# A change to a kernel

A Trainium2 kernel in raw Bass. Each change is traced through the code before it is run; then its result is given, and at the end why.

## The inputs

From the reference program:

~~~python
kernel_name = 'mk_seq_postln_d1_jaxref_r8_99d7b2'
~~~

The reference program's inputs, by name, type and shape:

~~~text
L0_attn_x: float32 [32, 256, 128]
L0_attn_qkv_w: float32 [384, 128]
L0_attn_qkv_b: float32 [384]
L0_attn_proj_w: float32 [128, 128]
L0_attn_proj_b: float32 [128]
L0_ffn_ln1_w: float32 [128]
L0_ffn_c_attn_w: float32 [128, 384]
L0_ffn_c_proj_w: float32 [128, 128]
L0_ffn_ln2_w: float32 [128]
L0_ffn_router_w: float32 [128, 8]
L0_ffn_w1: float32 [128, 2048]
L0_ffn_w2: float32 [2048, 128]
~~~

## The kernel

This version passes the check below. Parts that the changes do not touch are left out, as marked.

~~~python
import numpy as np
import concourse.bass as bass
from concourse import mybir
from contextlib import ExitStack
C = 128
SEQ, T = 32, 256
H, HD = 16, 8
E, F = 8, 256
P = 128
QUADS, J = 4, 4
PAIR = 2 * T
PAIRS = SEQ * T // PAIR
TILES = PAIR // P
NF = E * F // P
DATA = 3 * 32
ROWS = DATA + H
MSCALE = 64.0
# ... lines 18 to 20 left out
SCALE = HD ** -0.5
class Ring:
    def __init__(self, slots, base):
        self.slots, self.base, self.used = slots, base, 0
    def next(self):
# ... lines 26 to 31 stand in the diff
    def __call__(self, per, k):
        return self.i * per + (self.off * per + k + 1)
    def raw(self, per, k):
# ... lines 35 to 83 stand in the diff
    ALU, ACT, AX = mybir.AluOpType, mybir.ActivationFunctionType, mybir.AxisListType
    x_v = x.rearrange("(n t p) c -> n p t c", t=TILES, p=P)
    out_v = out.rearrange("(n t p) c -> n p t c", t=TILES, p=P)
    ctx = ExitStack()
    with ctx:
        def sb(name, shape, dt=f32):
            return ctx.enter_context(nc.sbuf_tensor(name, shape, dt))
        def sem(name):
            return ctx.enter_context(nc.semaphore(name))
        hid = sb("hid", [P, NF, PAIR])
# ... lines 94 to 102 left out
        projs = {"A": sb("proj_as", [P, C]), "B": sb("proj_bs", [P, C])}
# ... lines 104 to 106 left out
        lnw = {"B": sb("ln1s", [P, 1]), "M": sb("ln2s", [P, 1])}
# ... lines 108 to 111 left out
        epsc = sb("epsc", [P, TILES])
        halfc = sb("halfc", [P, TILES])
        order = sb("order", [P, TILES, E])
        L = {}
        for s in "AB":
            L[s] = dict(
# ... lines 118 to 125 left out
                u=sb(f"u{s}", [P, QUADS, T]),
                rec=sb(f"rec{s}", [P, 2, H]),
                o=sb(f"o{s}", [P, TILES, C]),
                scratch=nc.dram_tensor(f"scratch{s}", [2, 2, P, PAIR], f16, kind="Internal").ap(),
            )
            L[s]["ot"] = L[s]["o"][:, :, :].rearrange("p t c -> p (t c)")
# ... lines 132 to 138 stand in the diff
        x12 = sb("x12", [P, TILES, C])
        zm = sb("zm", [P, TILES, C])
        xsm = sb("xsm", [P, 2, PAIR], f16)
        tmp = sb("tmp", [P, 2, 4, C])
        part = sb("part", [P, 2, C])
        half = sb("half", [P, C])
# ... lines 145 to 147 left out
        mv = {k: sb(f"mv{k}", [P, TILES, 2]) for k in ("a", "b", "m", "o")}
        ve = {k: sb(f"ve{k}", [P, TILES]) for k in ("a", "b", "m", "o")}
        rstd = {k: sb(f"rstd{k}", [P, TILES]) for k in ("a", "b", "m", "o")}
        lg = sb("lg", [P, TILES, E])
# ... lines 152 to 161 left out
        gate = sb("gate", [P, TILES, E])
        d_ps = [ctx.enter_context(nc.psum_tensor(f"d_ps{i}", [P, 512], f32)) for i in range(2)]
        a_ps = [ctx.enter_context(nc.psum_tensor(f"a_ps{i}", [P, 1024], f32)) for i in range(2)]
        u_ps = {s: ctx.enter_context(nc.psum_tensor(f"u_ps{s}", [P, 2, T], f32)) for s in "AB"}
        loaded = sem("loaded")
        rows_set = sem("rows_set")
        wait_carried = sem("wait_carried")
        consts = sem("consts")
        zeroed = sem("zeroed")
        split_w = sem("split_w")
# ... lines 172 to 201 stand in the diff
        masked = csem("masked")
# ... lines 203 to 229 stand in the diff
            def end(self):
                for s, k in self.k.items():
# ... lines 232 to 240 stand in the diff
                if hi - lo == 1:
                    turn(lo)
# ... lines 243 to 250 stand in the diff
            for dst, src in ((wa_f, w_a), (bcol[:, :], b_cols), (wb_f, w_b),
                             (idf[:, :], ident), (ropes[:, :, :], rope), (bv[:, :], bv_row.partition_broadcast(P)),
                             (pb[:, :], pb_row.partition_broadcast(P)), (projs["A"][:, :], proj_a),
                             (masks[:, :], mask), (lnw["B"][:, :], ln1), (projs["B"][:, :], proj_b),
                             (lnw["M"][:, :], ln2), (rt_f, router), (w1_f, w1),
                             (w2s[:, :, :], w2)):
                sp.dma_start(dst, src).then_inc(loaded, 16)
# ... lines 258 to 274 stand in the diff
                    q_src, k_src = B["scratch"][0], B["scratch"][1]
                    for c, h in ((0, 0), (1, 0), (2, 1)):
                        sp.dma_start(B["qp"][32 * c:32 * c + 32, :, :],
                                     q_src[h].rearrange("(q r) n -> r q n", q=QUADS)).then_inc(Z["packed"], 16)
                    for c, h in ((0, 0), (1, 1), (2, 0)):
                        for j in range(J):
                            r = 32 * c + HD * j
                            sp.dma_start(B["kz"][r:r + HD, :, j, :],
# ... lines 283 to 305 stand in the diff
                pool.memset(order[:, :, e:e + 1], float(E - e))
            pool.memset(L["A"]["v"][:, :, :, :], 0.0).then_inc(consts, 1)
            pool.memset(L["B"]["v"][:, :, :, :], 0.0).then_inc(consts, 1)
            pool.wait_ge(consts, 4)
            for s in "AB":
# ... lines 311 to 336 stand in the diff
                    rsqrt("b")
                if (s, step) == ("M", "ln"):
                    rsqrt("m")
# ... lines 340 to 351 stand in the diff
                                       base=0, channel_multiplier=-1).then_inc(masked, 1)
# ... lines 353 to 359 stand in the diff
                    tm = tmp[:, n % 2]
                    pool.tensor_tensor(part[:, :, :], tm[:, 0:2, :], tm[:, 2:4, :], ALU.add).then_inc(pool_link["M"], 1)
                    pool.wait_ge(pool_link["M"], now.link("M"))
                    pool.tensor_tensor(half[:, :], part[:, 0, :], part[:, 1, :], ALU.add).then_inc(pool_link["M"], 1)
# ... lines 364 to 377 stand in the diff
                    slot, count = now.a.next()
                    n = 8 * b + u
                    act.wait_ge(a_full, count)
                    act.wait_ge(Z["pv_done"], t(16, n))
                    if s == "B" and u % 2:
# ... lines 383 to 396 stand in the diff
                    act.wait_ge(gate_done, t(1, 0))
                    act.activation(ed[:, :], diff[:, :], ACT.Exp).then_inc(ed_done, 1)
                if step == "up":
                    c, = args
# ... lines 401 to 415 stand in the diff
            pe.wait_ge(split_w, 8)
            def three(dst, wide, moving):
                for n, (a, b) in enumerate(((0, 0), (1, 0), (0, 1))):
                    last = pe.matmul(dst, wide(a), moving(b), start=n == 0, stop=n == 2)
                return last
            def turned(now, src):
                slot, count = now.d.next()
                pe.wait_ge(d_free, count)
# ... lines 424 to 431 stand in the diff
                        turned(now, xin)
                    else:
                        pe.wait_ge(z_done[s], t(1, 1))
# ... lines 435 to 441 stand in the diff
                        pe.wait_ge(d_free, count)
                        three(d_ps[slot][:, :], lambda a: w[:, a, g, :], lambda b: xs[:, b, :]).then_inc(d_full, 1)
                    slot, count = now.d.next()
                    pe.wait_ge(d_free, count)
# ... lines 446 to 448 left out
                    last.then_inc(d_full, 1)
                if step == "max":
                    b, q = args
                    B = L[s]
                    if b == 0 and q == 0:
                        pe.wait_ge(S[s]["packed"], t(PACKS, PACKS))
                    for qt in range(2):
# ... lines 456 to 464 left out
                        for h in range(2):
                            slot, count = now.d.next()
                            pe.wait_ge(d_free, count)
                            last = pe.matmul(d_ps[slot][:, :], wide, B["kz"][0:DATA, q, 2 * h:2 * h + 2, b * T:(b + 1) * T],
                                             start=True, stop=s == "A")
                            if s == "B":
                                last = pe.matmul(d_ps[slot][:, :].rearrange("p (j n) -> p j n", j=2)[:, :, P:T], big[:, :],
                                                 masks[:, :].unsqueeze(1).to_broadcast([P, 2, P]), start=False, stop=True)
# ... lines 473 to 479 stand in the diff
                        last = pe.transpose(d_ps[slot][0:H, qt * P:(qt + 1) * P], L[s]["mx"][:, b, qt, :], idf[:, :])
                    last.then_inc(d_full, 1)
                if step == "exp":
                    b, u = args
                    B = L[s]
                    q, kt = u // 2, u % 2
                    if u == 0:
                        pe.wait_ge(S[s]["mrows"][b], t(64, 64))
                    slot, count = now.a.next()
                    pe.wait_ge(a_free, count)
                    first = P if s == "B" and kt else 0
                    n = T - first
                    for j in range(J):
                        last = pe.matmul(a_ps[slot][:, j * n:(j + 1) * n], B["kz"][0:ROWS, q, j, b * T + kt * P:b * T + (kt + 1) * P],
                                         B["qp"][0:ROWS, q, b * T + first:(b + 1) * T], start=True, stop=True)
                    last.then_inc(a_full, 1)
                if step == "pv":
                    b, u = args
# ... lines 498 to 505 stand in the diff
                    for j in range(J):
                        last = pe.matmul(u_ps[s][32 * j:32 * j + 32, q % 2, first:T], B["v"][:, 2 * b + kt, J * q + j, :],
                                         B["pt"][:, u % 4, j, first:T], start=kt == 0, stop=kt == 1)
                    last.then_inc(Z["pv_done"], 1)
                if step == "ut":
                    b, qt = args
                    pe.wait_ge(S[s]["u_done"], t(4, 2 * b + 2))
                    slot, count = now.d.next()
                    pe.wait_ge(d_free, count)
                    for q in range(QUADS):
# ... lines 516 to 525 stand in the diff
                        last = pe.matmul(d_ps[slot][:, i * P:(i + 1) * P], L[s]["ot"][:, i * P:(i + 1) * P], projs[s][:, :],
# ... lines 527 to 533 stand in the diff
                        last = three(d_ps[slot][:, i * E:(i + 1) * E], lambda a: xsm[:, a, i * P:(i + 1) * P], lambda b: rts[:, b, :])
                    last.then_inc(d_full, 1)
                if step == "up":
                    c, = args
                    slot, count = now.a.next()
                    pe.wait_ge(a_free, count)
                    for k in range(2):
                        f = 2 * c + k
                        last = three(a_ps[slot][:, k * PAIR:(k + 1) * PAIR], lambda a: w1s[:, a, f * P:(f + 1) * P], lambda b: xsm[:, b, :])
                    last.then_inc(a_full, 1)
# ... lines 544 to 550 stand in the diff
                        for k in range(2):
                            f = 2 * (4 * g + e) + k
                            last = pe.matmul(d_ps[slot][:, e * C:(e + 1) * C], hid[:, f, tile * P:(tile + 1) * P], w2s[:, f, :],
                                             start=k == 0, stop=k == 1)
                    last.then_inc(d_full, 1)
            walk(pe, do)
        @block.vector
        def _(dve):
# ... lines 559 to 563 left out
            for f, hl in ((wa_f, lambda h: wa[:, h, :, :]), (wb_f, lambda h: wb[:, h, :, :]),
# ... lines 565 to 568 left out
                dve.tensor_tensor(hl(1), f, hl(0), ALU.subtract).then_inc(split_w, 1)
                k += 1
            dve.wait_ge(consts, 7)
            def ring(now):
# ... lines 573 to 586 stand in the diff
                    last.then_inc(stats_done[k], 1)
                def normalised(k, dst, src, done):
                    dve.wait_ge(rstd_done[k], t(1, 1))
                    for i in range(TILES):
                        last = dve.tensor_scalar(dst[:, i, :], src[:, i, :], mv[k][:, i, 0:1], rstd[k][:, i:i + 1], ALU.subtract, ALU.mult)
                    last.then_inc(done, 1)
# ... lines 593 to 631 stand in the diff
                    v = L[s]["v"]
                    for i in range(TILES):
                        src = ps[:, i * P:(i + 1) * P].rearrange("p (h d) -> p h d", d=HD)
                        if s == "A":
# ... lines 636 to 644 stand in the diff
                    for qt in range(2):
                        if s == "B" and qt == 0:
                            ps = ring(now)
                            dve.tensor_reduce(mx[:, b, 0, J * q:J * q + J], ps[:, :].rearrange("p (j n) -> p j n", j=J), AX.X, ALU.max).then_inc(d_free, 1)
                            continue
                        for h in range(2):
# ... lines 651 to 744 stand in the diff
                    tile, g = args
                    n = 2 * tile + g
# ... lines 747 to 755 stand in the diff
                    normalised("o", yout, acc, out_done)
            walk(dve, do, DVE_LINKS)
_INS = ["x", "w_a", "b_cols", "bv_row", "proj_a", "pb_row", "ln1", "w_b", "proj_b", "ln2", "router", "w1", "w2",
# ... lines 759 to 798 left out
    args = [nc.dram_tensor(f"in_{k}", arrays[k].shape, mybir.dt.from_np(arrays[k].dtype), kind="ExternalInput").ap() for k in _INS]
# ... lines 800 to 803 left out
~~~

## The check

Each version is built for the chip and then run in the instruction-level simulator with its race detector on. The run must end, and the outputs must be finite and agree with the reference within bounds. A version can fail by a data race, a semaphore race, a deadlock, NaN or inf, wrong values, a read of memory that it has not written, or a refusal by the build. The simulator fills memory that was never written with NaN and refuses most reads of bytes that still belong to an earlier tile. The race detector takes semaphore waits and drains, with what follows from them, as order. Queue order serves between TensorE's matmuls and transposes, except in the row-tile case below; on another engine it does not order a compute instruction's write after an earlier compute instruction's read, whatever the distance. It also counts as data races, when nothing orders them, two engines on one PSUM bank and 32-partition quadrant, reads included; two matmuls from different row tiles of one tiling mode into one bank and quadrant; and two Pool instructions in which different Q7 cores both read or both write the same 16 partitions, the cores being counted from each operand's start partition. A wait on an engine's compute instruction covers its earlier compute instructions. Most reads of SBUF or PSUM bytes last written under another tensor's name are refused, padding included.

## Change 1, to the kernel above

~~~diff
--- before.py
+++ after.py
@@ -26,6 +26,8 @@
         i = self.used
         self.used += 1
         return i % self.slots, self.base + (i + 1)
+    def freed(self, i):
+        return self.base + (i + 3)
 class Turn:
     def __init__(self, i, off):
         self.i, self.off = i, off
@@ -35,49 +37,63 @@
         return self.i * per + (self.off * per + k)
     def index(self):
         return self.i + self.off if self.off else self.i
-def stage_steps():
-    def attention(s):
-        steps = []
-        def maxima(b):
-            return [(s, "max", b, q) for q in range(QUADS)] + [(s, "mt", b)]
-        def weights(b):
-            out = []
-            for u in range(8):
-                out.append((s, "exp", b, u))
-                if u >= 2:
-                    out.append((s, "pv", b, u - 2))
-                if u == 6:
-                    out.append((s, "uev", b, 0))
-            return out + [(s, "pv", b, 6), (s, "pv", b, 7), (s, "uev", b, 1), (s, "ut", b, 0), (s, "ut", b, 1)]
-        steps += maxima(0)
-        steps += merge([weights(0), maxima(1)])
-        steps += weights(1)
-        return steps + [(s, "ot"), (s, "proj")]
-    a = [("A", "in"), ("A", "qkv"), ("A", "pack")] + attention("A") + [("A", "ln")]
-    b = [("B", "ln"), ("B", "in"), ("B", "qkv"), ("B", "pack")] + attention("B")
-    m = [("M", "ln"), ("M", "in"), ("M", "logits"), ("M", "route1"), ("M", "e2"), ("M", "route2")]
-    m += [("M", "up", c) for c in range(NF // 2)]
-    m += [("M", "down", t, g) for t in range(TILES) for g in range(2)]
-    m += [("M", "out")]
-    return {"A": a, "B": b, "M": m}
-def merge(lists):
+def merge(*lists):
     keyed = []
     for n, steps in enumerate(lists):
         keyed += [((k + 0.5) / len(steps), n, k, s) for k, s in enumerate(steps)]
     return [x[3] for x in sorted(keyed, key=lambda x: x[:3])]
-D_UNITS = {"A": 46, "B": 36, "M": 10}
-PACKS = 16 * (3 + 3 * J)
-A_UNITS = {"A": 16, "B": 16, "M": 8}
+def turn_steps():
+    def maxima(s, b):
+        return [(s, "max", b, q) for q in range(QUADS)] + [(s, "mt", b)]
+    def weights(s, b):
+        out = []
+        for u in range(8):
+            out.append((s, "exp", b, u))
+            if u == 6:
+                out.append((s, "uev", b, 0))
+            if u >= 2:
+                out.append((s, "pv", b, u - 2))
+        return out + [(s, "pv", b, 6), (s, "pv", b, 7), (s, "uev", b, 1), (s, "ut", b, 0), (s, "ut", b, 1)]
+    down = [("M", "down", t, g) for t in range(TILES) for g in range(2)]
+    route = [("M", k) for k in ("ln", "in", "logits", "route1", "e2", "route2")]
+    up = [("M", "up", c) for c in range(NF // 2)]
+    before_b = [("B", k) for k in ("ln", "in", "qkv", "pack")]
+    return (
+        merge(route + up, maxima("A", 0) + maxima("A", 1), before_b)
+        + merge(weights("A", 0) + weights("A", 1), maxima("B", 0) + merge(weights("B", 0), maxima("B", 1)), down[:5])
+        + merge([("A", "ot"), ("A", "proj"), ("A", "ln"), ("A0", "in"), ("A0", "qkv"), ("A0", "pack")],
+                weights("B", 1), down[5:] + [("M", "out")])
+        + [("B", "ot"), ("B", "proj")]
+    )
+SECTIONS = [
+    (0, 1, {"A0": 0}),
+    (1, 2, {"A0": 0, "A": -1}),
+    (2, 3, {"A0": 0, "A": -1, "B": -2}),
+    (3, PAIRS, {"A0": 0, "A": -1, "B": -2, "M": -3}),
+    (PAIRS, PAIRS + 1, {"A": -1, "B": -2, "M": -3}),
+    (PAIRS + 1, PAIRS + 2, {"B": -2, "M": -3}),
+    (PAIRS + 2, PAIRS + 3, {"M": -3}),
+]
+def d_units(s, step, *args):
+    if step == "max":
+        return 4 if s == "A" else 3
+    if step == "qkv":
+        return 5 if s == "A0" else 3
+    return int(step in ("in", "mt", "ut", "ot", "proj", "logits", "down"))
+def a_units(s, step, *args):
+    return int(step in ("exp", "up"))
 def sections():
-    stages = stage_steps()
     out = []
     for lo, hi, offs in SECTIONS:
-        lists = [stages[s] for s in "MBA" if s in offs]
-        out.append((lo, hi, offs, interleave(lists)))
+        steps = [x for x in turn_steps() if x[0] in offs]
+        d_at, a_at, nd, na = {}, {}, 0, 0
+        for x in steps:
+            d_at[x], a_at[x] = nd, na
+            nd, na = nd + d_units(*x), na + a_units(*x)
+        assert nd % 2 == 0 and na % 2 == 0
+        out.append((lo, hi, offs, steps, d_at, a_at, nd, na))
     return out
-SECTIONS = [(0, PAIRS, {"A": 0, "B": 0, "M": 0})]
-def interleave(lists):
-    return [x for l in lists[::-1] for x in l]
+PACKS = 16 * (3 + 3 * J)
 def program(nc, x, w_a, b_cols, bv_row, proj_a, pb_row, ln1, w_b, proj_b, ln2, router, w1, w2,
             ident, rope, mask, ones_rows, out):
     f32, f16 = mybir.dt.float32, mybir.dt.float16
@@ -132,7 +148,8 @@
         xin = sb("xin", [P, TILES, C])
         xpb = sb("xpb", [P, TILES, C])
         rot = sb("rot", [P, 4, PAIR])
-        ya = sb("ya", [P, TILES, C])
+        ya = xpb
+        x1r = sb("x1r", [P, TILES, C])
         x1 = sb("x1", [P, TILES, C])
         zb = sb("zb", [P, TILES, C])
         x2 = sb("x2", [P, TILES, C])
@@ -172,30 +189,22 @@
         d_full, d_free = sem("d_full"), sem("d_free")
         a_full, a_free = sem("a_full"), sem("a_free")
         counted = []
-        def csem(name):
-            counted.append(sem(name))
-            return counted[-1]
+        def csem(name, start=1):
+            counted.append((sem(name), start))
+            return counted[-1][0]
         x_loaded = csem("x_loaded")
         xpb_done = csem("xpb_done")
-        rot_done = csem("rot_done")
+        split_done = csem("split_done")
         out_stored = csem("out_stored")
         out_done = csem("out_done")
-        x1_done, x2_done = csem("x1_done"), csem("x2_done")
+        x1_done = csem("x1_done")
         S = {}
         for s in "AB":
-            S[s] = {k: csem(f"{k}_{s}") for k in (
-                "xs_done",
-                "split_done",
+            S[s] = {k: csem(f"{k}_{s}", 4 if k == "pv_done" else 1) for k in (
                 "stored",
                 "packed",
-                "v_done",
-                "mx_done",
-                "mt_done",
-                "exp_done",
                 "pv_done",
                 "u_done",
-                "o_done",
-                "ot_done",
             )}
             S[s]["mrows"] = [csem(f"mrows{b}_{s}") for b in range(2)]
         x12_done = csem("x12_done")
@@ -203,27 +212,29 @@
         z_done = {s: csem(f"z_done{s}") for s in "BM"}
         stats_done = {k: csem(f"stats_done_{k}") for k in ("a", "b", "m", "o")}
         rstd_done = {k: csem(f"rstd_done_{k}") for k in ("a", "b", "m", "o")}
-        xsm_done = csem("xsm_done")
         diff_done, ed_done, gate_done = csem("diff_done"), csem("ed_done"), csem("gate_done")
-        hid_done = csem("hid_done")
-        gated = csem("gated")
-        summed = csem("summed")
-        dve_link = {s: sem(f"dve_link_{s}") for s in "ABM"}
-        pool_link = {s: sem(f"pool_link_{s}") for s in "ABM"}
-        DVE_LINKS = {"A": 7, "B": 9, "M": 19}
-        POOL_LINKS = {"A": 5, "B": 1, "M": 18}
+        summed = csem("summed", 2)
+        dve_link = {s: sem(f"dve_link_{s}") for s in ("A0", "A", "B", "M")}
+        pool_link = {s: sem(f"pool_link_{s}") for s in ("A0", "A", "B", "M")}
+        DVE_LINKS = {"A0": 1, "A": 5, "B": 9, "M": 18}
+        POOL_LINKS = {"A0": 4, "A": 1, "B": 1, "M": 18}
         N_LOADS = 15
         plan = sections()
         class Now:
-            def __init__(self, i, lo, offs, base, links=None):
+            def __init__(self, i, section, base, links):
+                lo, _, offs, _, self.d_at, self.a_at, nd, na = section
                 self.turn = {s: Turn(i, o) for s, o in offs.items()}
-                nd = sum(D_UNITS[s] for s in offs)
-                na = sum(A_UNITS[s] for s in offs)
-                if isinstance(i, int):
-                    self.d, self.a = Ring(2, base[0]), Ring(2, base[1])
-                else:
-                    self.d, self.a = Ring(2, i * nd + (base[0] - lo * nd)), Ring(2, i * na + (base[1] - lo * na))
+                self.d = Ring(2, (i - lo) * nd + base[0] if isinstance(i, int) else i * nd + (base[0] - lo * nd))
+                self.a = Ring(2, (i - lo) * na + base[1] if isinstance(i, int) else i * na + (base[1] - lo * na))
                 self.per, self.k = links, {s: 0 for s in offs}
+            def d_done(self, *step, unit=0):
+                return self.d.freed(self.d_at[step] + unit)
+            def a_done(self, *step):
+                return self.a.freed(self.a_at[step])
+            def d_before(self):
+                return self.d.base + 2
+            def a_before(self):
+                return self.a.base + 2
             def link(self, s):
                 self.k[s] += 1
                 return self.turn[s].raw(self.per[s], self.k[s])
@@ -232,9 +243,10 @@
                     assert self.per is None or k == self.per[s], (s, k, self.per[s])
         def walk(eng, do, links=None):
             base = [0, 0]
-            for lo, hi, offs, steps in plan:
+            for section in plan:
+                lo, hi, _, steps, _, _, nd, na = section
                 def turn(i):
-                    now = Now(i, lo, offs, tuple(base), links)
+                    now = Now(i, section, tuple(base), links)
                     for step in steps:
                         do(now, *step)
                     now.end()
@@ -243,8 +255,8 @@
                 else:
                     with eng.Fori(lo, hi) as i:
                         turn(i)
-                base[0] += (hi - lo) * sum(D_UNITS[s] for s in offs)
-                base[1] += (hi - lo) * sum(A_UNITS[s] for s in offs)
+                base[0] += (hi - lo) * nd
+                base[1] += (hi - lo) * na
         block = ctx.enter_context(nc.Block())
         @block.sync
         def _(sp):
@@ -258,17 +270,22 @@
             sp.wait_ge(zeroed, 2)
             for s in "AB":
                 sp.dma_start(L[s]["kz"][DATA:ROWS, :, :, :], ones_rows).then_inc(rows_set, 16)
-            def do(now, s, step, *args):
-                t = now.turn[s]
-                if (s, step) == ("A", "in"):
-                    sp.wait_ge(S["A"]["xs_done"], t(1, 0))
+            def do(now, stage, step, *args):
+                t = now.turn[stage]
+                s = "A" if stage == "A0" else stage
+                if stage == "A0" and step == "in":
+                    sp.wait_ge(d_free, now.d_before())
                     sp.wait_ge(xpb_done, t(1, 0))
+                    sp.sem_inc(wait_carried, 1)
                     sp.dma_start(xin[:, :, :], x_v[t.index(), :, :, :]).then_inc(x_loaded, 16)
                 if step == "pack":
                     B, Z = L[s], S[s]
                     sp.wait_ge(Z["packed"], t(PACKS, 0))
                     for w in range(2):
-                        sp.wait_ge(Z["split_done"], t(2, w + 1))
+                        if s == "A":
+                            sp.wait_ge(split_done, t(2, w + 1))
+                        else:
+                            sp.wait_ge(d_free, now.d_done("B", "qkv", unit=w))
                         sp.dma_start(B["scratch"][w].rearrange("h p n -> p h n"), B["qs"][:, w, :, :]).then_inc(Z["stored"], 16)
                     sp.wait_ge(Z["pv_done"], t(16, 3))
                     sp.wait_ge(Z["stored"], t(32, 32))
@@ -283,23 +300,21 @@
                                          k_src[h].rearrange("(q j d) n -> j d q n", q=QUADS, j=J)[j]).then_inc(Z["packed"], 16)
                 if step == "mt":
                     b, = args
-                    sp.wait_ge(S[s]["mt_done"], t(2, b + 1))
+                    sp.wait_ge(d_free, now.d_done(s, "mt", b))
                     for q in range(QUADS):
                         sp.dma_start(L[s]["qp"][DATA:ROWS, q, b * T:(b + 1) * T], L[s]["mt"][:, b, :]).then_inc(S[s]["mrows"][b], 16)
                 if step == "out":
                     sp.wait_ge(out_done, t(1, 1))
+                    sp.sem_inc(wait_carried, 1)
                     sp.dma_start(out_v[t.index(), :, :, :], yout[:, :, :]).then_inc(out_stored, 16)
-            for q in counted[0::4]:
-                sp.sem_inc(q, 1)
+            for q, start in counted[0::4]:
+                sp.sem_inc(q, start)
             walk(sp, do)
             sp.wait_ge(out_stored, 1 + 16 * PAIRS)
         @block.gpsimd
         def _(pool):
-            for q in counted[1::4]:
-                pool.sem_inc(q, 1)
-            pool.sem_inc(summed, 1)
-            for s in "AB":
-                pool.sem_inc(S[s]["pv_done"], 3)
+            for q, start in counted[1::4]:
+                pool.sem_inc(q, start)
             pool.memset(epsc[:, :], EPS).then_inc(consts, 1)
             pool.memset(halfc[:, :], -0.5).then_inc(consts, 1)
             for e in range(E):
@@ -311,26 +326,27 @@
                 pool.memset(L[s]["v"][:, :, :, HD:HD + 1], 1.0).then_inc(consts, 1)
             pool.wait_ge(loaded, 16 * N_LOADS)
             pool.tensor_scalar(big[:, :], idf[:, :], DIAG, 0.0, ALU.mult, ALU.add).then_inc(consts, 1)
-            def do(now, s, step, *args):
-                t = now.turn[s]
+            def do(now, stage, step, *args):
+                t = now.turn[stage]
+                s = "A" if stage == "A0" else stage
                 def rsqrt(k, per_pair_credit=True):
                     pool.wait_ge(stats_done[k], t(1, 1))
-                    pool.tensor_tensor(ve[k][:, :], mv[k][:, :, 1], epsc[:, :], ALU.add).then_inc(pool_link[s], 1)
-                    pool.wait_ge(pool_link[s], now.link(s))
+                    pool.tensor_tensor(ve[k][:, :], mv[k][:, :, 1], epsc[:, :], ALU.add).then_inc(pool_link[stage], 1)
+                    pool.wait_ge(pool_link[stage], now.link(stage))
                     pool.tensor_tensor(rstd[k][:, :], ve[k][:, :], halfc[:, :], ALU.pow).then_inc(rstd_done[k], 1)
-                if (s, step) == ("A", "in"):
+                if stage == "A0" and step == "in":
                     pool.wait_ge(x_loaded, t(16, 16))
                     pool.wait_ge(x1_done, t(1, 0))
                     pool.tensor_tensor(xpb[:, :, :], xin[:, :, :], pb[:, :].unsqueeze(1).to_broadcast([P, TILES, C]), ALU.add).then_inc(xpb_done, 1)
-                if (s, step) == ("A", "qkv"):
+                if stage == "A0" and step == "qkv":
                     for w in range(2):
-                        pool.wait_ge(rot_done, t(4, 2 * w + 2))
+                        pool.wait_ge(d_free, now.d_done("A0", "qkv", unit=2 * w + 1))
                         pool.wait_ge(S["A"]["stored"], t(32, 0))
-                        pool.tensor_tensor(L["A"]["qs"][:, w, 0, :], rot[:, 2 * w, :], rot[:, 2 * w + 1, :], ALU.add).then_inc(pool_link["A"], 1)
-                        pool.wait_ge(pool_link["A"], now.link("A"))
-                        pool.tensor_tensor(rot[:, 2 * w, :], rot[:, 2 * w, :], rot[:, 2 * w + 1, :], ALU.add).then_inc(pool_link["A"], 1)
-                        pool.wait_ge(pool_link["A"], now.link("A"))
-                        pool.tensor_tensor(L["A"]["qs"][:, w, 1, :], rot[:, 2 * w, :], L["A"]["qs"][:, w, 0, :], ALU.subtract).then_inc(S["A"]["split_done"], 1)
+                        pool.tensor_tensor(L["A"]["qs"][:, w, 0, :], rot[:, 2 * w, :], rot[:, 2 * w + 1, :], ALU.add).then_inc(pool_link["A0"], 1)
+                        pool.wait_ge(pool_link["A0"], now.link("A0"))
+                        pool.tensor_tensor(rot[:, 2 * w, :], rot[:, 2 * w, :], rot[:, 2 * w + 1, :], ALU.add).then_inc(pool_link["A0"], 1)
+                        pool.wait_ge(pool_link["A0"], now.link("A0"))
+                        pool.tensor_tensor(L["A"]["qs"][:, w, 1, :], rot[:, 2 * w, :], L["A"]["qs"][:, w, 0, :], ALU.subtract).then_inc(split_done, 1)
                 if (s, step) == ("A", "ln"):
                     rsqrt("a")
                 if (s, step) == ("B", "ln"):
@@ -340,12 +356,12 @@
                 if (s, step) == ("M", "out"):
                     rsqrt("o")
                 if (s, step) == ("B", "proj"):
-                    pool.wait_ge(x2_done, t(1, 1))
-                    pool.tensor_tensor(x12[:, :, :], x2[:, :, :], x1[:, :, :], ALU.add).then_inc(x12_done, 1)
+                    pool.wait_ge(d_free, now.d_done("B", "proj"))
+                    pool.tensor_tensor(x12[:, :, :], x2[:, :, :], x1r[:, :, :], ALU.add).then_inc(x12_done, 1)
                 if (s, step) == ("B", "exp"):
                     b, u = args
                     kt = u % 2
-                    pool.wait_ge(S["B"]["exp_done"], t(16, 8 * b + u + 1))
+                    pool.wait_ge(a_free, now.a_done("B", "exp", b, u))
                     pool.sem_inc(wait_carried, 1)
                     v = L["B"]["pt"][:, u % 4, :, kt * P:(kt + 1) * P]
                     pool.affine_select(out=v, in_=v, pattern=[[0, J], [1, P]], compare_op=ALU.is_ge, fill=0.0,
@@ -353,7 +369,7 @@
                 if (s, step) == ("M", "down"):
                     tile, g = args
                     n = 2 * tile + g
-                    pool.wait_ge(gated, t(8, n + 1))
+                    pool.wait_ge(d_free, now.d_done("M", "down", tile, g))
                     if n == 0:
                         pool.wait_ge(out_done, t(1, 0))
                         pool.wait_ge(x12_done, t(1, 1))
@@ -364,14 +380,15 @@
                     pool.wait_ge(pool_link["M"], now.link("M"))
                     pool.tensor_tensor(acc[:, tile, :], half[:, :], x12[:, tile, :] if g == 0 else acc[:, tile, :], ALU.add).then_inc(summed, 1)
                     pool.wait_ge(summed, t(8, n + 2))
-            walk(pool, do, {"A": POOL_LINKS["A"], "B": POOL_LINKS["B"], "M": POOL_LINKS["M"]})
+            walk(pool, do, POOL_LINKS)
         @block.scalar
         def _(act):
-            for q in counted[2::4]:
-                act.sem_inc(q, 1)
+            for q, start in counted[2::4]:
+                act.sem_inc(q, start)
             act.sem_inc(a_free, 2)
-            def do(now, s, step, *args):
-                t = now.turn[s]
+            def do(now, stage, step, *args):
+                t = now.turn[stage]
+                s = "A" if stage == "A0" else stage
                 if step == "exp":
                     b, u = args
                     B, Z = L[s], S[s]
@@ -383,14 +400,12 @@
                         dst, src = B["pt"][:, u % 4, :, P:T], a_ps[slot][:, 0:J * P].rearrange("p (j n) -> p j n", j=J)
                     else:
                         dst, src = B["pt"][:, u % 4, :, :], a_ps[slot][:, :].rearrange("p (j n) -> p j n", j=J)
-                    act.activation(dst, src, ACT.Exp, scale=SCALE).then_inc(Z["exp_done"], 1)
-                    act.wait_ge(Z["exp_done"], t(16, n + 1))
-                    act.sem_inc(a_free, 1)
+                    act.activation(dst, src, ACT.Exp, scale=SCALE).then_inc(a_free, 1)
                 if step == "uev":
                     b, half_ = args
                     B, Z = L[s], S[s]
                     act.wait_ge(Z["pv_done"], t(16, 8 * b + 4 * half_ + 4 + 3))
-                    act.wait_ge(Z["o_done"], t(4, 2 * b))
+                    act.wait_ge(d_free, now.d_done(s, "ut", 0, 1) if b else now.d_before())
                     act.activation(B["u"][:, 2 * half_:2 * half_ + 2, :], u_ps[s][:, :, :], ACT.Copy).then_inc(Z["u_done"], 1)
                 if step == "e2":
                     act.wait_ge(diff_done, t(1, 1))
@@ -401,15 +416,13 @@
                     slot, count = now.a.next()
                     act.wait_ge(a_full, count)
                     if c == 0:
-                        act.wait_ge(gated, t(8, 0))
-                    act.activation(hid[:, 2 * c:2 * c + 2, :], a_ps[slot][:, :].rearrange("p (c n) -> p c n", c=2), ACT.Gelu).then_inc(hid_done, 1)
-                    act.wait_ge(hid_done, t(8, c + 1))
-                    act.sem_inc(a_free, 1)
+                        act.wait_ge(d_free, now.d_before())
+                    act.activation(hid[:, 2 * c:2 * c + 2, :], a_ps[slot][:, :].rearrange("p (c n) -> p c n", c=2), ACT.Gelu).then_inc(a_free, 1)
             walk(act, do)
         @block.tensor
         def _(pe):
-            for q in counted[3::4]:
-                pe.sem_inc(q, 1)
+            for q, start in counted[3::4]:
+                pe.sem_inc(q, start)
             pe.wait_ge(loaded, 16 * N_LOADS)
             pe.wait_ge(rows_set, 32)
             pe.wait_ge(consts, 7)
@@ -424,8 +437,9 @@
                 for i in range(TILES):
                     last = pe.transpose(d_ps[slot][:, i * P:(i + 1) * P], src[:, i, :], idf[:, :])
                 last.then_inc(d_full, 1)
-            def do(now, s, step, *args):
-                t = now.turn[s]
+            def do(now, stage, step, *args):
+                t = now.turn[stage]
+                s = "A" if stage == "A0" else stage
                 if step == "in":
                     if s == "A":
                         pe.wait_ge(x_loaded, t(16, 16))
@@ -435,7 +449,7 @@
                         turned(now, zb if s == "B" else zm)
                 if step == "qkv":
                     xs, w = L[s]["xs"], wa if s == "A" else wb
-                    pe.wait_ge(S[s]["xs_done"], t(1, 1))
+                    pe.wait_ge(d_free, now.d_done(stage, "in"))
                     n_t = 4 if s == "A" else 2
                     for g in range(n_t):
                         slot, count = now.d.next()
@@ -473,7 +487,7 @@
                             last.then_inc(d_full, 1)
                 if step == "mt":
                     b, = args
-                    pe.wait_ge(S[s]["mx_done"], t(2, b + 1))
+                    pe.wait_ge(d_free, now.d_done(s, "max", b, QUADS - 1, unit=3 if s == "A" else 2))
                     slot, count = now.d.next()
                     pe.wait_ge(d_free, count)
                     for qt in range(2):
@@ -498,8 +512,11 @@
                     B, Z = L[s], S[s]
                     q, kt = u // 2, u % 2
                     if b == 0 and u == 0:
-                        pe.wait_ge(Z["v_done"], t(1, 1))
-                    pe.wait_ge(masked if s == "B" else Z["exp_done"], t(16, 8 * b + u + 1))
+                        pe.wait_ge(d_free, now.d_before() if s == "A" else now.d_done("B", "qkv", unit=2))
+                    if s == "A":
+                        pe.wait_ge(a_free, now.a_done("A", "exp", b, u))
+                    else:
+                        pe.wait_ge(masked, t(16, 8 * b + u + 1))
                     if u % 4 == 0:
                         pe.wait_ge(Z["u_done"], t(4, 2 * b + u // 4))
                     first = P if s == "B" and kt else 0
@@ -516,10 +533,10 @@
                         last = pe.transpose(d_ps[slot][:, q * P:(q + 1) * P], L[s]["u"][:, q, qt * P:(qt + 1) * P], idf[:, :])
                     last.then_inc(d_full, 1)
                 if step == "ot":
-                    pe.wait_ge(S[s]["o_done"], t(4, 4))
+                    pe.wait_ge(d_free, now.d_done(s, "ut", 1, 1))
                     turned(now, L[s]["o"])
                 if step == "proj":
-                    pe.wait_ge(S[s]["ot_done"], t(1, 1))
+                    pe.wait_ge(d_free, now.d_done(s, "ot"))
                     slot, count = now.d.next()
                     pe.wait_ge(d_free, count)
                     for i in range(TILES):
@@ -527,7 +544,7 @@
                                          start=True, stop=True)
                     last.then_inc(d_full, 1)
                 if step == "logits":
-                    pe.wait_ge(xsm_done, t(1, 1))
+                    pe.wait_ge(d_free, now.d_done("M", "in"))
                     slot, count = now.d.next()
                     pe.wait_ge(d_free, count)
                     for i in range(TILES):
@@ -544,7 +561,7 @@
                 if step == "down":
                     tile, g = args
                     if g == 0:
-                        pe.wait_ge(hid_done, t(8, 8))
+                        pe.wait_ge(a_free, now.a_done("M", "up", NF // 2 - 1))
                     slot, count = now.d.next()
                     pe.wait_ge(d_free, count)
                     for e in range(4):
@@ -573,14 +590,15 @@
                 slot, count = now.d.next()
                 dve.wait_ge(d_full, count)
                 return d_ps[slot]
-            def do(now, s, step, *args):
-                t = now.turn[s]
-                link = dve_link[s]
+            def do(now, stage, step, *args):
+                t = now.turn[stage]
+                s = "A" if stage == "A0" else stage
+                link = dve_link[stage]
                 def stats_of(k, src):
                     for i in range(TILES):
                         last = dve.bn_stats(stats[k][:, i, :], src[:, i, :])
                     last.then_inc(link, 1)
-                    dve.wait_ge(link, now.link(s))
+                    dve.wait_ge(link, now.link(stage))
                     dve.sem_inc(wait_carried, 1)
                     for i in range(TILES):
                         last = dve.bn_aggr(mv[k][:, i, :], stats[k][:, i, :])
@@ -593,39 +611,31 @@
                 if step == "in":
                     xs = xsm if s == "M" else L[s]["xs"]
                     if s == "M":
-                        dve.wait_ge(hid_done, t(8, 0))
+                        dve.wait_ge(a_free, now.a_before())
                     ps = ring(now)
                     if s == "A":
                         dve.tensor_copy(xs[:, 0, :], ps[:, :]).then_inc(link, 1)
-                        dve.wait_ge(link, now.link(s))
-                        dve.tensor_tensor(xs[:, 1, :], ps[:, :], xs[:, 0, :], ALU.subtract).then_inc(S["A"]["xs_done"], 1)
-                        dve.wait_ge(S["A"]["xs_done"], t(1, 1))
+                        dve.wait_ge(link, now.link(stage))
+                        dve.tensor_tensor(xs[:, 1, :], ps[:, :], xs[:, 0, :], ALU.subtract).then_inc(d_free, 1)
                     else:
                         dve.tensor_scalar(xs[:, 0, :], ps[:, :], lnw[s][:, 0:1], None, ALU.mult).then_inc(link, 1)
-                        dve.wait_ge(link, now.link(s))
-                        done = xsm_done if s == "M" else S[s]["xs_done"]
-                        dve.scalar_tensor_tensor(xs[:, 1, :], ps[:, :], lnw[s][:, 0:1], xs[:, 0, :], ALU.mult, ALU.subtract).then_inc(done, 1)
-                        dve.wait_ge(done, t(1, 1))
-                    dve.sem_inc(d_free, 1)
-                if (s, step) == ("A", "qkv"):
-                    dve.wait_ge(S["A"]["split_done"], t(2, 0))
+                        dve.wait_ge(link, now.link(stage))
+                        dve.scalar_tensor_tensor(xs[:, 1, :], ps[:, :], lnw[s][:, 0:1], xs[:, 0, :], ALU.mult, ALU.subtract).then_inc(d_free, 1)
+                if stage == "A0" and step == "qkv":
+                    dve.wait_ge(split_done, t(2, 0))
                     for g in range(4):
                         ps = ring(now)
                         dve.scalar_tensor_tensor(rot[:, g, :].rearrange("p (b n) -> p b n", b=2), ps[:, :].rearrange("p (b n) -> p b n", b=2),
                                                  bcol[:, g:g + 1], ropes[:, g % 2, :].unsqueeze(1).to_broadcast([P, 2, T]),
-                                                 ALU.add, ALU.mult).then_inc(rot_done, 1)
-                        dve.wait_ge(rot_done, t(4, g + 1))
-                        dve.sem_inc(d_free, 1)
+                                                 ALU.add, ALU.mult).then_inc(d_free, 1)
                 if (s, step) == ("B", "qkv"):
                     dve.wait_ge(S["B"]["stored"], t(32, 0))
                     for g in range(2):
                         ps = ring(now)
                         qs = L["B"]["qs"]
                         dve.tensor_copy(qs[:, g, 0, :], ps[:, :]).then_inc(link, 1)
-                        dve.wait_ge(link, now.link(s))
-                        dve.tensor_tensor(qs[:, g, 1, :], ps[:, :], qs[:, g, 0, :], ALU.subtract).then_inc(S["B"]["split_done"], 1)
-                        dve.wait_ge(S["B"]["split_done"], t(2, g + 1))
-                        dve.sem_inc(d_free, 1)
+                        dve.wait_ge(link, now.link(stage))
+                        dve.tensor_tensor(qs[:, g, 1, :], ps[:, :], qs[:, g, 0, :], ALU.subtract).then_inc(d_free, 1)
                 if step == "qkv":
                     dve.wait_ge(S[s]["pv_done"], t(16, 3))
                     ps = ring(now)
@@ -636,9 +646,7 @@
                             last = dve.tensor_tensor(v[:, i, :, 0:HD], src, bv[:, :].rearrange("p (h d) -> p h d", d=HD), ALU.add)
                         else:
                             last = dve.tensor_copy(v[:, i, :, 0:HD], src)
-                    last.then_inc(S[s]["v_done"], 1)
-                    dve.wait_ge(S[s]["v_done"], t(1, 1))
-                    dve.sem_inc(d_free, 1)
+                    last.then_inc(d_free, 1)
                 if step == "max":
                     b, q = args
                     mx = L[s]["mx"]
@@ -651,94 +659,84 @@
                             ps = ring(now)
                             at = J * q + 2 * h
                             dve.tensor_reduce(mx[:, b, qt, at:at + 2], ps[:, :].rearrange("p (j n) -> p j n", j=2), AX.X, ALU.max).then_inc(d_free, 1)
-                    if q == QUADS - 1:
-                        dve.wait_ge(d_free, now.d.base + (now.d.used + 2))
-                        dve.sem_inc(S[s]["mx_done"], 1)
                 if step == "mt":
                     b, = args
                     for bb in range(2):
                         dve.wait_ge(S[s]["mrows"][bb], t(64, 0))
                     ps = ring(now)
-                    dve.tensor_scalar(L[s]["mt"][:, b, :], ps[0:H, 0:T], -1.0 / MSCALE, None, ALU.mult).then_inc(S[s]["mt_done"], 1)
-                    dve.wait_ge(S[s]["mt_done"], t(2, b + 1))
-                    dve.sem_inc(d_free, 1)
+                    dve.tensor_scalar(L[s]["mt"][:, b, :], ps[0:H, 0:T], -1.0 / MSCALE, None, ALU.mult).then_inc(d_free, 1)
                 if step == "ut":
                     b, qt = args
                     B = L[s]
                     ps = ring(now)
                     v = ps[:, :].rearrange("p (h r) -> p h r", r=32)
                     dve.reciprocal(B["rec"][:, qt, :], v[:, :, HD]).then_inc(link, 1)
-                    dve.wait_ge(link, now.link(s))
+                    dve.wait_ge(link, now.link(stage))
                     dve.tensor_tensor(B["o"][:, 2 * b + qt, :].rearrange("p (h d) -> p h d", d=HD), v[:, :, 0:HD],
-                                      B["rec"][:, qt, :].unsqueeze(2).to_broadcast([P, H, HD]), ALU.mult).then_inc(S[s]["o_done"], 1)
-                    dve.wait_ge(S[s]["o_done"], t(4, 2 * b + qt + 1))
-                    dve.sem_inc(d_free, 1)
+                                      B["rec"][:, qt, :].unsqueeze(2).to_broadcast([P, H, HD]), ALU.mult).then_inc(d_free, 1)
                 if step == "ot":
                     ps = ring(now)
-                    dve.tensor_copy(L[s]["ot"], ps[:, :]).then_inc(S[s]["ot_done"], 1)
-                    dve.wait_ge(S[s]["ot_done"], t(1, 1))
-                    dve.sem_inc(d_free, 1)
+                    dve.tensor_copy(L[s]["ot"], ps[:, :]).then_inc(d_free, 1)
                 if step == "proj":
                     if s == "A":
                         dve.wait_ge(xpb_done, t(1, 1))
                         dst, res = ya, xpb
                     else:
                         dve.wait_ge(x12_done, t(1, 0))
-                        dst, res = x2, x1
+                        dst, res = x2, x1r
                     ps = ring(now)
-                    dve.tensor_tensor(dst[:, :, :], ps[:, :].rearrange("p (t c) -> p t c", t=TILES), res[:, :, :], ALU.add).then_inc(link, 1)
-                    dve.wait_ge(link, now.link(s))
-                    dve.sem_inc(d_free, 1)
-                    if s == "B":
-                        dve.sem_inc(x2_done, 1)
+                    dve.tensor_tensor(dst[:, :, :], ps[:, :].rearrange("p (t c) -> p t c", t=TILES), res[:, :, :], ALU.add).then_inc(d_free, 1)
                 if (s, step) == ("A", "ln"):
+                    dve.wait_ge(d_free, now.d_done("A", "proj"))
                     stats_of("a", ya)
+                    normalised("a", x1, ya, x1_done)
+                if (s, step) == ("B", "ln"):
+                    dve.wait_ge(x1_done, t(1, 1))
+                    stats_of("b", x1)
                     dve.wait_ge(x12_done, t(1, 0))
-                    normalised("a", x1, ya, x1_done)
-                    dve.wait_ge(x1_done, t(1, 1))
-                if (s, step) == ("B", "ln"):
-                    stats_of("b", x1)
+                    dve.tensor_copy(x1r[:, :, :], x1[:, :, :]).then_inc(link, 1)
+                    dve.wait_ge(link, now.link(stage))
                     normalised("b", zb, x1, z_done["B"])
                 if (s, step) == ("M", "ln"):
+                    dve.wait_ge(d_free, now.d_before())
                     stats_of("m", x2)
                     dve.wait_ge(out_stored, t(16, 0))
                     normalised("m", zm, x2, z_done["M"])
                 if step == "logits":
                     ps = ring(now)
-                    dve.tensor_copy(lg[:, :, :], ps[:, 0:TILES * E].rearrange("p (t e) -> p t e", e=E)).then_inc(link, 1)
-                    dve.wait_ge(link, now.link(s))
-                    dve.sem_inc(d_free, 1)
+                    dve.tensor_copy(lg[:, :, :], ps[:, 0:TILES * E].rearrange("p (t e) -> p t e", e=E)).then_inc(d_free, 1)
                 def wide(ap):
                     return ap.unsqueeze(2).to_broadcast([P, TILES, E])
                 def choose(n, src):
                     dve.tensor_reduce(best[:, n, :], src, AX.X, ALU.max).then_inc(link, 1)
-                    dve.wait_ge(link, now.link(s))
+                    dve.wait_ge(link, now.link(stage))
                     dve.tensor_tensor(eq[:, :, :], src, wide(best[:, n, :]), ALU.is_ge).then_inc(link, 1)
-                    dve.wait_ge(link, now.link(s))
+                    dve.wait_ge(link, now.link(stage))
                     dve.tensor_tensor(eq[:, :, :], eq[:, :, :], order[:, :, :], ALU.mult).then_inc(link, 1)
-                    dve.wait_ge(link, now.link(s))
+                    dve.wait_ge(link, now.link(stage))
                     dve.tensor_reduce(turn_[:, :], eq[:, :, :], AX.X, ALU.max).then_inc(link, 1)
-                    dve.wait_ge(link, now.link(s))
+                    dve.wait_ge(link, now.link(stage))
                     dve.tensor_tensor(sel[:, n, :, :], eq[:, :, :], wide(turn_[:, :]), ALU.is_equal).then_inc(link, 1)
-                    dve.wait_ge(link, now.link(s))
+                    dve.wait_ge(link, now.link(stage))
                 if step == "route1":
+                    dve.wait_ge(d_free, now.d_done("M", "logits"))
                     choose(0, lg[:, :, :])
                     dve.scalar_tensor_tensor(rest[:, :, :], sel[:, 0, :, :], -3.0e38, lg[:, :, :], ALU.mult, ALU.add).then_inc(link, 1)
-                    dve.wait_ge(link, now.link(s))
+                    dve.wait_ge(link, now.link(stage))
                     choose(1, rest[:, :, :])
                     dve.tensor_tensor(diff[:, :], best[:, 1, :], best[:, 0, :], ALU.subtract).then_inc(diff_done, 1)
                 if step == "route2":
                     dve.wait_ge(ed_done, t(1, 1))
                     dve.tensor_scalar(den[:, :], ed[:, :], 1.0, None, ALU.add).then_inc(link, 1)
-                    dve.wait_ge(link, now.link(s))
+                    dve.wait_ge(link, now.link(stage))
                     dve.reciprocal(wts[:, 0, :], den[:, :]).then_inc(link, 1)
-                    dve.wait_ge(link, now.link(s))
+                    dve.wait_ge(link, now.link(stage))
                     dve.tensor_tensor(wts[:, 1, :], wts[:, 0, :], ed[:, :], ALU.mult).then_inc(link, 1)
-                    dve.wait_ge(link, now.link(s))
+                    dve.wait_ge(link, now.link(stage))
                     for n in range(2):
                         last = dve.tensor_tensor(gsel[:, n, :, :], sel[:, n, :, :], wide(wts[:, n, :]), ALU.mult)
                     last.then_inc(link, 1)
-                    dve.wait_ge(link, now.link(s))
+                    dve.wait_ge(link, now.link(stage))
                     dve.tensor_tensor(gate[:, :, :], gsel[:, 0, :, :], gsel[:, 1, :, :], ALU.add).then_inc(gate_done, 1)
                     dve.wait_ge(gate_done, t(1, 1))
                 if step == "down":
@@ -747,9 +745,7 @@
                     dve.wait_ge(summed, t(8, n))
                     ps = ring(now)
                     dve.tensor_tensor(tmp[:, n % 2], ps[:, :].rearrange("p (e c) -> p e c", e=4),
-                                      gate[:, tile, 4 * g:4 * g + 4].unsqueeze(2).to_broadcast([P, 4, C]), ALU.mult).then_inc(gated, 1)
-                    dve.wait_ge(gated, t(8, n + 1))
-                    dve.sem_inc(d_free, 1)
+                                      gate[:, tile, 4 * g:4 * g + 4].unsqueeze(2).to_broadcast([P, 4, C]), ALU.mult).then_inc(d_free, 1)
                 if (s, step) == ("M", "out"):
                     dve.wait_ge(summed, t(8, 8 + 1))
                     stats_of("o", acc)
~~~

### Trace

1. Hunks in order:
- `Ring.freed(i)` gives `base+i+3`.
- `turn_steps`, `SECTIONS`, `d_units`, `a_units` replace the serial plan. A0, A, B, M run at offsets 0, -1, -2, -3.
- `ya = xpb`; new buffer `x1r`.
- `csem` takes a start credit; many semaphores go. Link counts change.
- `Now` gains `d_done`, `a_done`, `d_before`, `a_before`.
- SP, Pool, ACT, PE and DVE wait on `d_free`/`a_free` in place of the removed semaphores.
- `uev` half 0 moves ahead of `pv` 4; `x1r` is copied in B `ln`.

2. Ring arithmetic. Does `freed` name the right release? `act.sem_inc(a_free, 2)` starts a_free at 2; the d_free credit is in unprinted lines, but the unchanged `next` needs the same 2. Unit 0 may be filled at base+1, and its release brings the count to base+3, which is `freed(0)`. `d_before` = base+2 says every earlier turn's unit is released. Only DVE increments d_free and only ACT a_free, in step order, so a threshold names one unit.

3. Unit counts. A0: 1+5 = 6. A: 32 max, 2 mt, 4 ut, ot, proj = 40. B: 1+3+24+2+4+2 = 36. M: 1+1+8 = 10. Section totals are 6, 46, 82, 92, 86, 46, 10, all even, so slot parity persists. PAIRS = 16; the loop runs 3..15 with base 6+46+82 = 134, so at i=3 `i*92+(134-276)` = 134. At i=8 it is 594; at i=15, 1238. After it, 134+13*92 = 1330 is the next base. Exp/up totals 16, 32, 40 are even too.

4. Do link constants agree? DVE A0: `in` 1. A: 4 ut + 1 stats = 5. B: `in` 1, qkv 2, ut 4, stats 1, copy 1 = 9. M: ln 1, in 1, two `choose` 10, rest 1, route2 4, out 1 = 18. Pool: A0 4, A 1, B 1, M 2+8*2 = 18. They agree.

5. Credits. `pv_done` starts at 4 where before it had 1+3; `summed` starts at 2 as before. Exp n of an A pair p waits 16p+n+1, which is 4+16p+(n-3): pv n-4 done, freeing `pt[u % 4]`. DVE down n waits 8p+n+1, so Pool has finished n-2 and `tmp[n % 2]` is free. `out` waits 8p+10 = 2+8(p+1), all eight.

6. `ya = xpb`: can Pool overwrite xpb while DVE still reads it? A0 pair i waits `x1_done, t(1, 0)` = i+1, credit 1 plus pairs 0..i-1. `normalised("a", x1, ya, x1_done)` is the last reader and precedes A0 `in` in group 3 (.417 against .583). DVE proj in place waits `xpb_done, t(1, 1)`, and ln waits `d_done("A", "proj")`. Closed.

7. x1 against x1r. At turn i, A `ln` writes x1 of pair i-1 after B `ln` of pair i-2 read it in group 1. Queue order does not order that DVE write after a read, but `dve.wait_ge(d_free, now.d_done("A", "proj"))` is met by a later DVE instruction and covers it. x1r is written after `x12_done, t(1, 0)`, that is after Pool's read for pair i-3; B proj reads it after the waited link; Pool reads it after `d_done("B", "proj")`. The bytes have a writer before their first read.

8. x2 and x12. M `ln` of pair i-3 waits `d_before`, which includes B proj, the last step of turn i-1. B proj at turn i waits `x12_done` = i-1, so Pool has read x2 of pair i-3. Pool writes the new x12 after all eight down steps, each ending in a `summed` wait; down n=0 waits x12_done i-1, that pair's value.

9. xin, xsm, hid. SP reloads xin after `d_before` (last turn's PE transposes) and `xpb_done` (Pool). DVE refills xsm after `a_before`; logits had been consumed through d_full. ACT refills hid after `d_before`, when the previous turn's down units are free; PE down waits `a_done("M", "up", 7)`.

10. Does dropping `v_done` expose v? For A, v was written in the previous turn, so `d_before` covers it; for B it is qkv unit 2, the third of three. DVE rewrites v after `pv_done, t(16, 3)` = 16i+4, every earlier pair done. The pack DMA into kz and qp takes the same wait, and A's exp reads precede those pv on PE.

11. The uev move. uev 0 needs pv 0..3; pv 3 follows exp 5, so it precedes uev 0 in the list. pv 4 waits `u_done, t(4, 2b+1)`, given by uev 0, now earlier. The u_ps bank is thus not written while ACT reads it; pv 4 of q=2 lands in half 0 after that. For b=1, ACT waits `d_done(s, "ut", 0, 1)`, earlier in the list, before overwriting u.

12. Removed waits and releases. Formerly an operation completed, was waited for, then d_free rose; now the operation itself raises it. The Trainium skill (PSUM page) says a semaphore update attached to an engine instruction fires on completion, so the bank is free then. Where two operations read the bank (`in`, ut, B qkv), the increment sits on the second. The v unit's increment is on the last of four, which covers the earlier ones. RAW pairs keep waits: route1 on `d_done("M", "logits")`, proj on `ot`, ot on the last ut, mt on max unit 3 or 2. rec is rewritten after the ACT wait on ut(0,1), passed on through u_done and d_full.

13. A0 rotations: Pool reads rot after units 1 and 3; DVE overwrites after `split_done, t(2, 0)`; SP stores qs at `t(2, w+1)`; Pool rewrites qs after `stored`. M yout waits through `out_stored, t(16, 0)` at M `ln`.

14. Deadlock. All engines walk one list, so, with every count reached, a hang between steps needs a wait on a later step. In group 1, SP meets B pack (.875) before A mt 1 (.95), but pack needs only B qkv (.625) and earlier pairs. In group 3, M out (.875) precedes A0 pack (.917) and depends on down steps already listed. B max needs pack of group 1; A max needs the previous turn's pack; B ln needs A ln of the previous turn. Every wait looks backward.

15. Build matters. PSUM is unchanged at 2+4+2 banks; x1r replaces ya byte for byte. Keys such as `("A0", "in")` exist in `d_at` wherever used. Negative constants such as -142 appear in loop expressions; the sum is positive, and the printed lines show no restriction.

16. The riskiest access is the in-place xpb/ya with its cross-turn refill, closed by `pool.wait_ge(x1_done, t(1, 0))`; next is the x1 overwrite, closed by the A proj wait. No open fault remains, so the forecast is that the check is met, with residual doubt on unprinted lines.

Verdict before the run: it passes the check (chance of passing: 84 in 100).

### Result

The version passed the check.

## Why change 1 passed

A near version deadlocked:

~~~text
DeadlockException: Deadlock detected!
simulate(): machine quiescent with 43 timeline(s) still parked — deadlock:
  core 0 I-1297: parked on SemWait { wait: SyncWait { sync_type: semaphore, id: 108, ant_name: Some("a_full"), wait_mode: sem_ge_imm, wait_value: Some(36), wait_reg: None }, receive_overhead_ns: 4 }
  core 0 I-179: parked on SemWait { wait: SyncWait { sync_type: semaphore, id: 107, ant_name: Some("d_free"), wait_mode: sem_ge_imm, wait_value: Some(120), wait_reg: None }, receive_overhead_ns: 0 }
[cut]
~~~

From that version to this one:

~~~diff
--- before.py
+++ after.py
@@ -50,8 +50,8 @@
         for u in range(8):
             out.append((s, "exp", b, u))
+            if u == 6:
+                out.append((s, "uev", b, 0))
             if u >= 2:
                 out.append((s, "pv", b, u - 2))
-            if u == 6:
-                out.append((s, "uev", b, 0))
         return out + [(s, "pv", b, 6), (s, "pv", b, 7), (s, "uev", b, 1), (s, "ut", b, 0), (s, "ut", b, 1)]
     down = [("M", "down", t, g) for t in range(TILES) for g in range(2)]
~~~

The easiest break is the order of `uev` and `pv` in `weights`. PE's `pv` 4 waits `pe.wait_ge(Z["u_done"], t(4, 2 * b + u // 4))`, which only ACT's `uev` 0 raises. The code's rule: every engine walks one merged list in order, so a wait met by an earlier step, or by the same step where no two engines wait for each other inside it, is safe, while one met by a later step hangs if another engine must first pass a step between them that depends on the waiting engine. Here `uev` 0 is appended before the `pv` at `u == 6`, and of the `pv` steps it needs only 0 to 3.

The near version listed `pv` 4 first. At turn 2, B's `pv` 4 then has key 19.5/30 = 0.650 and its `uev` 0 has 20.5/30 = 0.683; A's `("A", "exp", 1, 4)`, at 26.5/40 = 0.6625, falls between. PE stops at `pv` 4; ACT stops at A's exp, whose matmul PE has not issued; `uev` 0 is behind it. The count agrees: base 16, then 12 A exps and 7 B exps before it, so unit 19 waits for 36, the message's `a_full` 36. The `d_free` 120 wait is likely SP's on B's `mt` 1: 52 + 65 + 3. The message names no engine.

With the swapped lines, ACT passes `uev` 0 first, PE issues A's exp and then `pv` 4. The chip was not run.

The trace in hindsight. Step 11 decided it: it saw that `uev` 0 is "now earlier" than `pv` 4 and needs `pv` 0 to 3; step 14 gave the test between steps, a hang "needs a wait on a later step". Neither worked out which step could fall between the two, as A's exp 4 does here, so the danger of the reverse order was not shown. Step 16 named the xpb/ya reuse as the riskiest access instead; its closing wait holds in the printed code. The `d_free` starting credit in step 2 rested on left-out lines, and step 15 left the negative constants such as -142 open; the pass settles both for the simulator.

To carry over. When stages are merged into one list that all engines walk in order, check that each step that raises a semaphore is listed before the step that waits for it, and look for another stage's step falling between the two.
